# A change to a kernel

A Trainium2 kernel in raw Bass for eight cores. Each change is traced through the code before it is run; then its result is given, and at the end why.

## The inputs

From the reference program:

~~~python
kernel_name = 'mk_seq_postln_d1_jaxref_4096_a620c1'
def setup_inputs(seed: int = 0):
    np.random.seed(seed)
    _w = jnp.asarray
    def _L0_attn_setup():
        import jax, jax.numpy as jnp
        import numpy as np
        from jax import lax
        BLOCK_LEN = 128
        NEG_INF = -1000000000.0
        key = jax.random.key(seed)
        ks = jax.random.split(key, 8)
        N, L, Dm = (2, 8192, 4096)
        W, H, dh = (1024, 16, 64)
        s = lambda fan: 1.0 / np.sqrt(fan)
        return {'inputs': jax.random.normal(ks[0], (N, L, Dm), jnp.float32), 'conv_w': jax.random.normal(ks[1], (3, Dm, 3 * W), jnp.float32) * s(3 * Dm), 'conv_b': jnp.zeros((3 * W,), jnp.float32), 'wq': jax.random.normal(ks[2], (W, H, dh), jnp.float32) * s(W), 'bq': jnp.zeros((H, dh), jnp.float32), 'wk': jax.random.normal(ks[3], (W, H, dh), jnp.float32) * s(W), 'bk': jnp.zeros((H, dh), jnp.float32), 'wv': jax.random.normal(ks[4], (W, H, dh), jnp.float32) * s(W), 'bv': jnp.zeros((H, dh), jnp.float32), 'wo': jax.random.normal(ks[5], (H, dh, W), jnp.float32) * s(H * dh), 'bo': jnp.zeros((W,), jnp.float32), 'proj_w': jax.random.normal(ks[6], (W, Dm), jnp.float32) * s(W), 'proj_b': jnp.zeros((Dm,), jnp.float32)}
    _L0_attn_in = _L0_attn_setup()
    def _L0_ffn_setup():
        import jax, jax.numpy as jnp
        import numpy as np
        B, L, H, Dh, M = (4, 2048, 16, 256, 1024)
        D = H * Dh
        key = jax.random.key(seed)
        kx, ku, kd, kp = jax.random.split(key, 4)
        x = jax.random.normal(kx, (B, L, D), dtype=jnp.float32)
        up = jax.random.normal(ku, (H, Dh, M), dtype=jnp.float32)
        down = jax.random.normal(kd, (H, M, Dh), dtype=jnp.float32)
        perm = jax.random.permutation(kp, D)
        return {'x': x, 'up': up, 'down': down, 'perm': perm}
    _L0_ffn_in = _L0_ffn_setup()
    _d = {
        "L0_attn_inputs": _L0_attn_in["inputs"],
        "L0_attn_conv_w": _L0_attn_in["conv_w"],
        "L0_attn_conv_b": _L0_attn_in["conv_b"],
        "L0_attn_wq": _L0_attn_in["wq"],
        "L0_attn_bq": _L0_attn_in["bq"],
        "L0_attn_wk": _L0_attn_in["wk"],
        "L0_attn_bk": _L0_attn_in["bk"],
        "L0_attn_wv": _L0_attn_in["wv"],
        "L0_attn_bv": _L0_attn_in["bv"],
        "L0_attn_wo": _L0_attn_in["wo"],
        "L0_attn_bo": _L0_attn_in["bo"],
        "L0_attn_proj_w": _L0_attn_in["proj_w"],
        "L0_attn_proj_b": _L0_attn_in["proj_b"],
        "L0_ffn_up": _L0_ffn_in["up"],
        "L0_ffn_down": _L0_ffn_in["down"],
        "L0_ffn_perm": _L0_ffn_in["perm"],
    }
    _x0 = _d["L0_attn_inputs"]
    _d["L0_attn_inputs"] = jax.random.normal(jax.random.fold_in(jax.random.key(seed), 1), (1, 8192, 4096), dtype=_x0.dtype)
    del _x0
    return _d
~~~

## The kernel

This version passes the check below. Parts that the changes do not touch are left out, as marked.

~~~python
import numpy as np
import ml_dtypes
import concourse.bass as bass
import concourse.mybir as mybir
from contextlib import ExitStack
from concourse.bass_utils import run_bass_kernel_spmd
F32 = mybir.dt.float32
BF16 = mybir.dt.bfloat16
I32 = mybir.dt.int32
AF = mybir.ActivationFunctionType
ALU = mybir.AluOpType
AX = mybir.AxisListType
NCORE = 8
T = 1024
D = 4096
W = 1024
H = 16
CO = 3072
NB = 8
NG = 8
GROUPS = ([(c, g) for g in range(NG) for c in (0, 1)]
          + [(c, g) for c in range(2, 23) for g in range(NG)]
          + [(23, g) for g in (4, 5, 6, 7, 1, 2, 3, 0)])
LAST = {c: max(i for i, cg in enumerate(GROUPS) if cg[0] == c) for c in range(24)}
TAIL = len(GROUPS) - NG
EVAC0 = {LAST[c] + 2: c for c in range(23)}
EVAC1 = {LAST[c] + (3 if c else 2): c for c in range(23)}
SEMS = ['cset', 'ck', 'xst0', 'xst1', 'xst2', 'xst3', 'xst4',
        'wst0', 'wst1', 'wst2', 'wld',
        'dve_v', 'dve_t', 'dve_u', 'act_u', 'pe_u', 'act_a', 'dve_ev',
        'dve_const', 'dve_khz',
        'pe_qkv', 'act_qkv',
# ... lines 33 to 43 stand in the diff
    return fold(ap, shape)
def f32(t, o32, *shape):
    n = int(np.prod(shape))
    return fold(t[:, o32:o32 + n], shape)
def fold(ap, shape):
    if len(shape) == 1:
        return ap
    names = [f"d{i}" for i in range(len(shape))]
    return ap.rearrange("p (" + " ".join(names) + ") -> p " + " ".join(names),
                        **{n: s for n, s in zip(names, shape)})
class Mem:
    def __init__(self, nc, ent):
        self.nc = nc
        self.dram(nc)
        sb = lambda n, s, d: ent(nc.sbuf_tensor(n, s, d))
        self.c_ident = sb("c_ident", [128, 128], BF16)
        self.c_mask = sb("c_mask", [128, 128], BF16)
        self.c_perm = sb("c_perm", [128, 32], I32)
        self.c_convb = sb("c_convb", [128, 24], F32)
        self.c_bq = sb("c_bq", [128, 8], F32)
        self.c_bqs = sb("c_bqs", [128, 8], F32)
        self.c_bk = sb("c_bk", [128, 8], F32)
        self.c_bv = sb("c_bv", [128, 8], F32)
        self.c_bvb = sb("c_bvb", [128, 8], BF16)
# ... lines 68 to 83 stand in the diff
        self.wstage = f32(AR, 45056, 3, 3, 512)
        self.U = bf(AR, 49664, 2, 4, 4, 128)
        self.Uf = bf(AR, 49664, 2, 4, 512)
        self.tsum = f32(AR, 51712, 512)
        self.half = sb("half", [128, 512], F32)[:, :]
        self.qh = bf(AR1, 0, 8, 1024)
        self.khLz = f32(AR1, 4096, 4096)
        self.khHz = f32(AR1, 8192, 4096)
# ... lines 92 to 134 stand in the diff
    def dram(self, nc):
# ... lines 136 to 142 stand in the diff
        self.d_wk = ein("wk", [W, W], F32)
        self.d_wv = ein("wv", [W, W], F32)
        self.d_bq = ein("bq", [128, 8], F32)
        self.d_bk = ein("bk", [128, 8], F32)
# ... lines 147 to 171 stand in the diff
        return self.flat[:, pr * 1024:(pr + 1) * 1024]
QKV_SEQ = ([('q', m, tt) for m in range(8) for tt in range(2)]
           + [('k', m, tt) for m in range(8) for tt in range(2)]
           + [('v', b, mh) for b in range(NB) for mh in range(2)])
def tensor_prog(t, M, S):
    for i, (c, g) in enumerate(GROUPS):
        t.wait_ge(S['act_u'], i + 1)
        t.wait_ge(S['dve_u'], i + 1)
        if c < 2:
            t.wait_ge(S['dve_v'], 2 * g + 2)
        elif i == 0 or GROUPS[i - 1][0] != c:
            t.wait_ge(S['dve_ev'], 2 * (c - 1))
        for k in range(4):
            for j, u in enumerate((0, 2, 3, 1)):
                mm = t.matmul(M.bank((c % 2) * 4 + j), M.U[:, i % 2, u, k, :],
                              M.V[:, g * 4 + k, j, :],
                              start=(i % 8 == 0 and k == 0) if c > 1 else (g == 0 and k == 0),
                              stop=(i == LAST[c] and k == 3))
        mm.then_inc(S['pe_u'], 1)
    for i, (kind, a, b) in enumerate(QKV_SEQ):
        if i == 0:
            t.wait_ge(S['wld'], 16)
            t.wait_ge(S['dve_ev'], 46)
        if i == 16:
            t.wait_ge(S['wld'], 32)
        if i == 32:
            t.wait_ge(S['wld'], 48)
# ... lines 199 to 201 left out
        for k in range(8):
            if kind == 'q':
                l, r = M.wq[:, k, a * 128:(a + 1) * 128], M.qkv[:, k, b * 512:(b + 1) * 512]
            elif kind == 'k':
# ... lines 206 to 208 left out
            mm = t.matmul(M.bank(i % 2), l, r, start=(k == 0), stop=(k == 7))
        mm.then_inc(S['pe_qkv'], 1)
    for it in range(16):
# ... lines 212 to 224 left out
        for hl in range(8):
            mm = t.matmul(sc8[:, hl, :], M.c_ident[:, :], M.c_mask[:, :],
                          start=False, stop=(hl % 4 == 3))
        mm.then_inc(S['pe_sc'], 1)
# ... lines 229 to 231 left out
        for hl in range(8):
            mm = t.transpose(M.ptbank[pr][:, hl * 128:(hl + 1) * 128],
                             M.p[:, hl, :], M.c_ident[:, :])
        mm.then_inc(S['pe_tp'], 1)
# ... lines 236 to 239 left out
        for hl in range(8):
            h = hg * 8 + hl
            off = (h % 2) * 64
            mm = t.matmul(ob[off:off + 64, hl // 2, :],
                          M.vh[:, b, h * 64:(h + 1) * 64], M.pT4[:, pr, hl, :],
                          start=True, stop=True,
                          tile_position=(0, 64) if h % 2 else None)
        mm.then_inc(S['pe_o'], 1)
    t.wait_ge(S['act_o'], 16)
    t.wait_ge(S['wld'], 64)
    for mo in range(8):
        for kc in range(8):
            mm = t.matmul(M.PS[:, 1, mo:mo + 1], M.wo[:, kc, mo * 128:(mo + 1) * 128],
                          M.c_bvb[:, kc:kc + 1], start=(kc == 0), stop=(kc == 7))
    mm.then_inc(S['pe_bvwo'], 1)
    for i in range(16):
        m, tt = i // 2, i % 2
        if i == 0:
            t.wait_ge(S['dve_bvwo'], 1)
        if i >= 2:
            t.wait_ge(S['act_wo'], i - 1)
        for c in range(8):
            mm = t.matmul(M.bank(i % 2), M.wo[:, c, m * 128:(m + 1) * 128],
# ... lines 263 to 359 stand in the diff
    v.tensor_copy(M.c_bvb[:, :], M.c_bv[:, :]).then_inc(S['dve_const'], 1)
    xst = [S[f'xst{n}'] for n in range(5)]
    wst = [S[f'wst{n}'] for n in range(3)]
    def inputs(xg):
        v.wait_ge(xst[xg % 5], 16 * (xg // 5 + 1))
        e, o = M.xstage5[:, xg % 5, :, 0, :], M.xstage5[:, xg % 5, :, 1, :]
        e0, e1, o0, o1 = e[:, :, 0:512], e[:, :, 1:513], o[:, :, 0:512], o[:, :, 1:513]
        out = M.V[:, 2 * xg:2 * xg + 2, :, :]
        v.tensor_sub(out[:, :, 0, :], e0, e1)
        v.tensor_add(out[:, :, 1, :], o0, e1)
        v.tensor_sub(out[:, :, 2, :], e1, o0)
        v.tensor_sub(out[:, :, 3, :], o1, o0).then_inc(S['dve_v'], 1)
    nt = 0
    gathered = M.qkv.rearrange("p c (b r n) -> p c b r n", b=8, r=2)
    def half_out(c, sign, r, last_u):
        nonlocal nt
        ps = [M.bank((c % 2) * 4 + j) for j in range(4)]
        v.wait_ge(S['act_a'], c + 1)
        v.wait_ge(S['dve_u'], last_u)
        v.wait_ge(S['dve_ev'], 2 * c + r)
        v.scalar_tensor_tensor(M.tsum, ps[2], sign, M.half,
                               ALU.mult, ALU.add).then_inc(S['dve_t'], 1)
# ... lines 382 to 387 left out
    for i, (c, g) in enumerate(GROUPS):
# ... lines 389 to 394 left out
        if i:
            v.wait_ge(S['dve_u'], i)
# ... lines 397 to 405 left out
        v.tensor_sub(M.Uf[:, i % 2, 3, :], M.tsum, w[:, 2, :]).then_inc(S['dve_u'], 1)
# ... lines 407 to 412 left out
    v.wait_ge(S['pe_u'], TAIL + 6)
    v.memset(M.khHz[0:64, :], 0).then_inc(S['dve_khz'], 1)
    half_out(23, 0.5, 0, len(GROUPS))
    half_out(23, -0.5, 1, len(GROUPS))
    for it in range(16):
        pr = it % 2
        v.wait_ge(S['pe_sc'], it + 1)
        v.reduce_max(M.nmx[:, pr:pr + 1], M.scores(pr), axis=AX.X,
                     negate=True).then_inc(S['dve_red'], 1)
        v.wait_ge(S['act_exp'], it + 1)
        v.reduce_sum(M.ssum8, M.p, axis=AX.X).then_inc(S['dve_soft'], 1)
        v.wait_ge(S['dve_soft'], 2 * it + 1)
        v.reciprocal(M.rec8, M.ssum8).then_inc(S['dve_soft'], 1)
        v.wait_ge(S['dve_soft'], 2 * it + 2)
        for hl in range(8):
            op = v.tensor_scalar(M.p[:, hl, :], M.p[:, hl, :],
                                 M.rec8[:, hl:hl + 1], None, ALU.mult)
        op.then_inc(S['dve_p'], 1)
        v.wait_ge(S['pe_tp'], it + 1)
        if it >= 2:
            v.wait_ge(S['pe_o'], it - 1)
        v.tensor_copy(M.pT2[:, pr, :], M.ptbank[pr]).then_inc(S['dve_pt'], 1)
# ... lines 435 to 508 stand in the diff
        s.wait_ge(S['pe_u'], LAST[c] + 1)
        if c >= 1:
            s.wait_ge(S['dve_ev'], 2 * c)
        s.activation(M.half, M.bank((c % 2) * 4 + 1), AF.Identity,
                     bias=M.c_convb[:, c:c + 1], scale=0.5).then_inc(S['act_a'], 1)
    for i, (c, g) in enumerate(GROUPS):
        s.wait_ge(wst[i % 3], 16 * (i // 3 + 1))
        if i >= 2:
            s.wait_ge(S['pe_u'], i - 1)
        if i == 0:
            s.wait_ge(S['ck'], 144)
        s.activation(M.Uf[:, i % 2, 0:2, :], M.wstage[:, i % 3, 0:2, :],
                     AF.Identity).then_inc(S['act_u'], 1)
        if i in EVAC0:
            half(EVAC0[i])
    half(23)
    s.wait_ge(S['dve_const'], 2)
    for i, (kind, a, b) in enumerate(QKV_SEQ):
        bk, cols = M.bank(i % 2), slice(b * 512, (b + 1) * 512)
        s.wait_ge(S['pe_qkv'], i + 1)
        if kind == 'q':
            op = s.activation(M.qh[:, a, cols], bk, AF.Identity,
                              bias=M.c_bqs[:, a:a + 1], scale=0.125)
        elif kind == 'k':
            s.activation(M.khL[0:64, a, cols], bk[0:64, :], AF.Identity,
                         bias=M.c_bk[0:64, a:a + 1])
            op = s.activation(M.khH[64:128, a, cols], bk[64:128, :], AF.Identity,
                              bias=M.c_bk[64:128, a:a + 1])
        else:
            op = s.activation(M.vh[:, a, cols], bk, AF.Identity)
        op.then_inc(S['act_qkv'], 1)
    pf = M.p.rearrange("p a b -> p (a b)")
    for it in range(16):
        b, hg, pr = it // 2, it % 2, it % 2
        s.wait_ge(S['dve_red'], it + 1)
        if it >= 1:
            s.wait_ge(S['pe_tp'], it)
        s.activation(pf, M.scores(pr), AF.Exp,
                     bias=M.nmx[:, pr:pr + 1]).then_inc(S['act_exp'], 1)
        s.wait_ge(S['pe_o'], it + 1)
        s.activation(M.o[:, hg * 4:(hg + 1) * 4, b * 128:(b + 1) * 128],
                     M.obank(pr), AF.Identity).then_inc(S['act_o'], 1)
    s.wait_ge(S['dve_bvwo'], 1)
    for i in range(16):
        m, tt = i // 2, i % 2
# ... lines 554 to 600 stand in the diff
                     (M.c_bk, M.d_bk), (M.c_bv, M.d_bv), (M.c_bo, M.d_bo),
                     (M.c_projb, M.d_pb)]:
        g.dma_start(dst[:, :], src[:, :]).then_inc(S['ck'], 16)
    wmat = lambda d: d.ap().rearrange("(c p) m -> p c m", p=128)
    for n, (dst, src) in enumerate([(M.wq, M.d_wq), (M.wk, M.d_wk), (M.wv, M.d_wv)]):
        g.wait_ge(S['pe_u'], TAIL + 1 + n)
        if n:
            g.wait_ge(S['wld'], 16 * n)
        g.dma_start(dst, wmat(src)).then_inc(S['wld'], 16)
# ... lines 610 to 663 stand in the diff
    def inputs(xg):
        if xg >= 5:
            y.wait_ge(S['dve_v'], xg - 4)
        y.dma_start(M.xstage5[:, xg % 5, :, :, :], M.xeo[xg, :, :, :, :]).then_inc(xst[xg % 5], 16)
    for i, (c, g) in enumerate(GROUPS):
        if c < 2:
            inputs(2 * g + c)
        if i >= 3:
# ... lines 672 to 689 stand in the diff
    M = Mem(nc, es.enter_context)
    S = {n: es.enter_context(nc.semaphore(n)) for n in SEMS}
    with nc.Block() as block:
        @block.tensor
        def _(t):
            tensor_prog(t, M, S)
        @block.vector
        def _(v):
            vector_prog(v, M, S)
        @block.scalar
        def _(s):
            scalar_prog(s, M, S)
        @block.gpsimd
        def _(g):
            gpsimd_prog(g, M, S)
        @block.sync
        def _(y):
            sync_prog(y, M, S)
    return nc
def kernel(**inputs):
    x = np.ascontiguousarray(
        np.asarray(inputs["L0_attn_inputs"], np.float32).reshape(8192, D))
    gpad = np.zeros((8320, D), np.float32)
    gpad[1:8193] = x
    tok = np.arange(T).reshape(NB, 64, 2).transpose(0, 2, 1).reshape(-1)
    order = tok[:128]
    causal = order[:, None] >= order[None, :]
    mask = np.where(causal, np.float32(0.0), np.float32(-1e9))
    ident = np.eye(128, dtype=ml_dtypes.bfloat16)
    def get(n, *shape):
        return np.asarray(inputs["L0_" + n], np.float32).reshape(*shape)
    def cols(n, c):
        return np.ascontiguousarray(get(n, c, 128).T)
    common = {
        "conv_w": np.ascontiguousarray(
            get("attn_conv_w", 3, NG, 4, 128, 24, 128)[[0, 2, 1]]
            .transpose(4, 1, 3, 0, 2, 5)).reshape(24, NG, 128, 3, 512),
        "conv_b": cols("attn_conv_b", 24),
        "wq": np.ascontiguousarray(get("attn_wq", W, W)),
        "wk": np.ascontiguousarray(get("attn_wk", W, W)),
        "wv": np.ascontiguousarray(get("attn_wv", W, W)),
        "bq": cols("attn_bq", 8),
        "bk": cols("attn_bk", 8),
# ... lines 733 to 742 stand in the diff
    }
    in_maps = []
    for c in range(NCORE):
# ... lines 746 to 757 stand in the diff
~~~

## The check

Each version is built for the chip and then run in the instruction-level simulator with its race detector on. The run must end, and the outputs must be finite and agree with the reference within bounds. A version can fail by a data race, a semaphore race, a deadlock, NaN or inf, wrong values, a read of memory that it has not written, or a refusal by the build. The simulator fills memory that was never written with NaN and refuses most reads of bytes that still belong to an earlier tile.

## Change 1, to the kernel above

~~~diff
--- before.py
+++ after.py
@@ -33,11 +33,25 @@
         'pe_sc', 'dve_red', 'act_exp', 'dve_soft', 'dve_p', 'pe_tp', 'dve_pt',
         'pe_o', 'act_o',
         'pe_bvwo', 'dve_bvwo', 'pe_wo', 'act_wo',
-        'xs0', 'xs1', 'pe_pj', 'dve_s1', 'act_sq', 'pe_st', 'yst0', 'yst1',
-        'dve_ln', 'act_sd', 'pe_bc',
-        'gat0', 'gat1', 'upl0', 'upl1', 'dnl0', 'dnl1', 'sct0', 'sct1',
-        'dve_n', 'dve_yp', 'pe_up', 'act_g', 'pe_dn', 'dve_s2', 'dve_c2',
-        'pe_st2', 's2l0', 's2l1', 'dve_fs', 'dve_fin', 'out0', 'out1']
+        'pw0', 'pw1', 'pw2', 'pw3', 'xs0', 'xs1', 'xs2', 'yst0', 'yst1', 'yst2',
+        'pe_pj', 'dve_s1', 'act_sq', 'pe_st',
+        'act_fq', 'pe_fm', 'pe_fe', 'dve_f', 'act_sd',
+        'dve_n', 'dve_yp', 'pe_up', 'act_g', 'pe_dn', 'dve_s2', 'act_c', 'pe_s2',
+        'dve_lo', 'dve_lt']
+SEMS += [f'wl{n}' for n in range(9)] + [f'gat{n}' for n in range(8)]
+SEMS += [f'sct{n}' for n in range(8)]
+TASKS = [(h, 0) for h in range(H)] + [(h, 1) for h in range(H - 1, -1, -1)]
+NT = len(TASKS)
+NR = 24
+NW = 9
+WSLOT = (4, 5, 8, 0, 1, 2, 3, 6, 7)
+RELOAD = H - NW
+def wslot(t):
+    h, hf = TASKS[t]
+    if hf and h < RELOAD:
+        owner = H - 1 - (RELOAD - 1 - h)
+        return WSLOT[owner % NW], (3 if owner >= NW else 2)
+    return WSLOT[h % NW], (2 if h >= NW else 1)
 def bf(t, o32, *shape):
     n = int(np.prod(shape))
     ap = t[:, o32:o32 + n // 2].bitcast(BF16)
@@ -68,16 +82,15 @@
         self.c_bvwo = sb("c_bvwo", [128, 8], F32)
         self.c_bo = sb("c_bo", [128, 8], F32)
         self.c_projb = sb("c_projb", [128, 32], F32)
-        self.c_onesb = sb("c_onesb", [128, 1], BF16)
-        self.c_onesr = sb("c_onesr", [1, 128], F32)
-        self.c_eps = sb("c_eps", [1, 1], F32)
+        self.c_ones = sb("c_ones", [128, 64], BF16)
+        self.c_onesf = sb("c_onesf", [128, 128], F32)
+        self.c_eps = sb("c_eps", [128, 1], F32)
         AR = sb("AR", [128, 52256], F32)
         AR1 = AR[:, 0:16384]
         AR2 = AR[:, 16384:32768]
         AR3 = AR[:, 32768:45056]
         SC = AR[:, 45056:49152]
         SC2 = AR[:, 49152:50720]
-        SR = AR[:, 50720:52256]
         self.PS = ent(nc.psum_tensor("PS", [128, 8, 512], F32))
         self.V = bf(AR, 0, 32, 4, 512)
         self.xstage5 = f32(AR, 32768, 5, 2, 2, 513)
@@ -92,43 +105,33 @@
         self.khL = bf(AR1, 4096, 8, 1024)
         self.khH = bf(AR1, 8192, 8, 1024)
         self.vh = bf(AR1, 12288, 8, 1024)
-        self.s1 = f32(AR1, 0, 32, 512)
-        self.yp = f32(AR1, 0, 2, 2, 1024)
-        self.ypbf = bf(AR1, 4096, 2, 2, 1024)
-        self.hid = bf(AR1, 6144, 8, 1024)
-        self.s2h = f32(AR1, 10240, 2, 2, 1024)
-        self.sfin = f32(AR1, 0, 2, 2048)
-        self.ofin = f32(AR1, 4096, 2, 2048)
-        self.s2bf = bf(AR2, 0, 2, 2048)
-        self.sq2bf = bf(AR2, 4096, 2, 2048)
+        self.R = f32(AR, 0, NR, 2, 512)
+        self.Wring = bf(AR, 24576, NW, 4096)
+        self.Wup = bf(AR, 24576, NW, 2, 2, 1024)[:, :, 0, :, :]
+        self.Wdn = bf(AR, 24576, NW, 2, 8, 256)[:, :, 1, :, :]
+        self.yp = bf(AR, 43008, 4, 2, 512)
+        self.hid = bf(AR, 45056, 2, 8, 512)
+        self.mean = f32(AR, 49152, 2, 512)
+        self.rstd = f32(AR, 50176, 2, 512)
+        self.sstat = bf(AR, 51200, 2, 2, 512)
+        self.xstage = f32(AR, 45056, 3, 2, 512)
+        self.s1 = f32(AR, 10240, 3, 2, 512)
+        self.s1bf = bf(AR, 13312, 2, 2, 512)
+        self.sqbf = bf(AR, 14336, 2, 2, 512)
         self.wq = bf(AR2, 0, 8, 1024)
         self.wk = bf(AR2, 4096, 8, 1024)
         self.wv = bf(AR2, 8192, 8, 1024)
-        self.pw = bf(AR2, 0, 8, 4096)
+        self.pw = bf(AR2, 0, 4, 8, 1024)
         self.qkv = bf(AR3, 0, 24, 1024)
         self.o = bf(AR3, 0, 8, 1024)
         self.ao = bf(AR3, 4096, 8, 1024)
         self.wo = bf(AR3, 8192, 8, 1024)
-        self.xstage = f32(AR3, 0, 2, 4, 512)
-        self.m_rep = f32(AR3, 8192, 1024)
-        self.A_rep = f32(AR3, 9216, 1024)
-        self.m2bc = f32(AR3, 8192, 2, 512)
-        self.A2bc = f32(AR3, 9216, 2, 512)
-        self.m2rep = f32(AR3, 0, 2048)
-        self.A2rep = f32(AR3, 2048, 2048)
-        self.s1bf = bf(SC, 2048, 2, 512)
-        self.sqbf = bf(SC, 2560, 2, 512)
-        self.up_bf = bf(SC, 0, 2, 2, 1024)
-        self.dn_bf = bf(SC, 2048, 2, 8, 256)
         self.p = bf(SC2, 0, 8, 128)
         self.pT4 = bf(SC2, 512, 2, 8, 128)
         self.pT2 = bf(SC2, 512, 2, 1024)
         self.nmx = f32(SC2, 1536, 8)
         self.ssum8 = f32(SC2, 1544, 8)
         self.rec8 = f32(SC2, 1552, 8)
-        self.slotA = SR[0:1, 0:512]
-        self.slotB = SR[0:1, 512:1024]
-        self.slotC = SR[0:1, 1024:1536]
         self.flat = self.PS[:, :, :].rearrange("p b n -> p (b n)")
         self.ptbank = [self.PS[:, 4, :].bitcast(BF16),
                        self.PS[:, 7, :].bitcast(BF16)]
@@ -136,7 +139,7 @@
         def ein(n, s, d):
             return nc.dram_tensor(n, s, d, kind="ExternalInput")
         self.xeo = ein("xeo", [16, 128, 2, 2, 513], F32)
-        self.xT = ein("xT", [D, T], F32)
+        self.xT = ein("xT", [2, 16, 128, 2, 512], F32)
         self.conv_w = ein("conv_w", [24, NG, 128, 3, 512], F32)
         self.conv_b = ein("conv_b", [128, 24], F32)
         self.d_wq = ein("wq", [W, W], F32)
@@ -147,25 +150,19 @@
         self.d_bv = ein("bv", [128, 8], F32)
         self.d_wo = ein("wo", [W, W], F32)
         self.d_bo = ein("bo", [128, 8], F32)
-        self.d_pw = ein("proj_w", [W, D], F32)
+        self.d_pw = ein("proj_w", [4, 128, 8, 1024], F32)
         self.d_pb = ein("proj_b", [128, 32], F32)
-        self.d_up = ein("up", [H, 256, 1024], F32)
-        self.d_dn = ein("down", [H, 1024, 256], F32)
+        self.d_ffn = ein("ffn", [H, 128, 4096], F32)
         self.d_perm = ein("perm", [128, 32], I32)
         self.d_mask = ein("mask", [128, 128], BF16)
         self.d_ident = ein("ident", [128, 128], BF16)
-        self.out_fm = nc.dram_tensor("out_fm", [D, T], F32, kind="ExternalOutput")
-        self.y_sc = nc.dram_tensor("y_sc", [D, T], F32, kind="Internal")
-        self.s2_sc = nc.dram_tensor("s2_sc", [D, T], F32, kind="Internal")
-        rows = lambda t: t.ap().rearrange("(c p) n -> p c n", p=128)
-        self.xT_r = rows(self.xT)
-        self.y_r = rows(self.y_sc)
-        self.s2_r = rows(self.s2_sc)
-        self.out_r = rows(self.out_fm)
+        self.out = [nc.dram_tensor(f"out{n}", [D, 512], F32, kind="ExternalOutput")
+                    for n in range(2)]
+        self.y = [nc.dram_tensor(f"y{n}", [D, 512], F32, kind="Internal")
+                  for n in range(2)]
+        self.y_r = [t.ap().rearrange("(c p) n -> p c n", p=128) for t in self.y]
     def bank(self, b):
         return self.PS[:, b, :]
-    def row(self, b):
-        return self.PS[0:1, b, :]
     def obank(self, pr):
         return self.PS[:, 6 if pr else 5, :].rearrange("p (j n) -> p j n", j=4)
     def scores(self, pr):
@@ -263,97 +260,104 @@
                           M.o[:, c, tt * 512:(tt + 1) * 512],
                           start=(c == 0), stop=(c == 7))
         mm.then_inc(S['pe_wo'], 1)
-    t.wait_ge(S['wld'], 80)
+    def fin_mean(k, bank):
+        t.wait_ge(S['act_fq'], k + 1)
+        t.matmul(M.bank(bank), M.c_onesf[0:64, :], M.half[0:64, :],
+                 start=True, stop=True).then_inc(S['pe_fm'], 1)
+    def fin_sq(k, bank):
+        if bank == 7:
+            t.wait_ge(S['dve_f'], 4 * k + 1)
+        t.matmul(M.bank(bank), M.c_onesf[64:128, :], M.half[64:128, :],
+                 start=True, stop=True).then_inc(S['pe_fe'], 1)
+    def colsums(s, q, first, last):
+        for j in range(2):
+            t.matmul(M.PS[0:64, 6, :], M.c_ones[:, :], s[:, j, :],
+                     start=(first and j == 0), stop=(last and j == 1))
+        for j in range(2):
+            mm = t.matmul(M.PS[64:128, 6, :], M.c_ones[:, :], q[:, j, :],
+                          start=(first and j == 0), stop=(last and j == 1),
+                          tile_position=(0, 64))
+        return mm
+    def stats(p):
+        t.wait_ge(S['act_sq'], p + 1)
+        if p == 16:
+            t.wait_ge(S['act_fq'], 1)
+        colsums(M.s1bf[:, p % 2, :, :], M.sqbf[:, p % 2, :, :],
+                p % 16 == 0, p % 16 == 15).then_inc(S['pe_st'], 1)
     t.wait_ge(S['act_wo'], 16)
     t.wait_ge(S['cset'], 3)
-    for tt in range(2):
-        def stats(pn):
-            t.wait_ge(S['act_sq'], tt * 32 + pn + 1)
-            t.matmul(M.row(2), M.c_onesb[:, :], M.s1bf[:, pn % 2, :],
-                     start=(pn == 0), stop=(pn == 31))
-            t.matmul(M.row(3), M.c_onesb[:, :], M.sqbf[:, pn % 2, :],
-                     start=(pn == 0), stop=(pn == 31)).then_inc(S['pe_st'], 1)
-        for n in range(32):
-            fn = tt * 32 + n
-            if fn >= 2:
-                t.wait_ge(S['dve_s1'], fn - 1)
-            for k in range(8):
-                mm = t.matmul(M.bank(fn % 2), M.pw[:, k, n * 128:(n + 1) * 128],
-                              M.ao[:, k, tt * 512:(tt + 1) * 512],
-                              start=(k == 0), stop=(k == 7))
-            mm.then_inc(S['pe_pj'], 1)
-            if n >= 2:
-                stats(n - 2)
-        stats(30)
-        stats(31)
-        t.wait_ge(S['dve_ln'], 8 * tt + 6)
-        t.matmul(M.bank(4), M.c_onesr[:, :], M.slotA, start=True, stop=True)
-        t.matmul(M.bank(5), M.c_onesr[:, :], M.slotB, start=True,
-                 stop=True).then_inc(S['pe_bc'], 1)
-    upl, dnl = [S['upl0'], S['upl1']], [S['dnl0'], S['dnl1']]
-    def stats2(hs, m):
-        q, ch, tt = m // 4, (m // 2) % 2, m % 2
-        if m == 0:
-            t.wait_ge(S['dve_c2'], hs + 1)
-        src = M.s2bf if q == 0 else M.sq2bf
-        mm = t.matmul(M.row(4 + 2 * q + tt), M.c_onesb[:, :],
-                      src[:, hs % 2, ch * 1024 + tt * 512:ch * 1024 + (tt + 1) * 512],
-                      start=(hs == 0 and ch == 0), stop=(hs == H - 1 and ch == 1))
-        if m == 7:
-            mm.then_inc(S['pe_st2'], 1)
-    for h in range(H):
-        for m in range(8):
-            mf = h * 8 + m
-            if m == 0:
-                t.wait_ge(upl[h % 2], 16 * (h // 2 + 1))
-                t.wait_ge(S['dve_yp'], h + 1)
-                if h >= 1:
-                    t.wait_ge(S['dve_s2'], 2 * h)
-            if mf >= 2:
-                t.wait_ge(S['act_g'], mf - 1)
-            for tt in range(2):
+    for i in range(64):
+        hf, n = i // 32, i % 32
+        if hf == 0 and n % 8 == 0:
+            t.wait_ge(S[f'pw{n // 8}'], 16)
+        if i >= 4:
+            t.wait_ge(S['dve_s1'], i - 3)
+        for k in range(8):
+            mm = t.matmul(M.bank(i % 4), M.pw[:, n // 8, k, (n % 8) * 128:(n % 8 + 1) * 128],
+                          M.ao[:, k, hf * 512:(hf + 1) * 512],
+                          start=(k == 0), stop=(k == 7))
+        mm.then_inc(S['pe_pj'], 1)
+        if i % 2 and i >= 5:
+            stats((i - 5) // 2)
+        if i == 39:
+            fin_mean(0, 4)
+            fin_sq(0, 5)
+    def up(n):
+        slot, load = wslot(n)
+        t.wait_ge(S[f'wl{slot}'], 16 * load)
+        t.wait_ge(S['dve_yp'], n + 1)
+        if n == 0:
+            t.wait_ge(S['dve_s1'], 64)
+        for mp in range(4):
+            turn = 4 * n + mp
+            if turn >= 2:
+                t.wait_ge(S['act_g'], turn - 1)
+            for m in range(2):
+                col = (2 * mp + m) * 128
                 for kc in range(2):
-                    mm = t.matmul(M.bank((m % 2) * 2 + tt),
-                                  M.up_bf[:, h % 2, kc, m * 128:(m + 1) * 128],
-                                  M.ypbf[:, h % 2, kc, tt * 512:(tt + 1) * 512],
+                    mm = t.matmul(M.bank(2 * (turn % 2) + m),
+                                  M.Wup[:, slot, kc, col:col + 128], M.yp[:, n % 4, kc, :],
                                   start=(kc == 0), stop=(kc == 1))
             mm.then_inc(S['pe_up'], 1)
-            if h >= 1:
-                stats2(h - 1, m)
-        t.wait_ge(S['act_g'], h * 8 + 8)
-        t.wait_ge(dnl[h % 2], 16 * (h // 2 + 1))
+    def down(n):
+        slot, _ = wslot(n)
+        t.wait_ge(S['act_g'], 4 * n + 4)
+        if n == 0:
+            t.wait_ge(S['dve_f'], 3)
+        else:
+            t.wait_ge(S['dve_s2'], n)
         for dh in range(2):
-            for tt in range(2):
-                for mc in range(8):
-                    mm = t.matmul(M.bank(dh * 2 + tt),
-                                  M.dn_bf[:, h % 2, mc, dh * 128:(dh + 1) * 128],
-                                  M.hid[:, mc, tt * 512:(tt + 1) * 512],
-                                  start=(mc == 0), stop=(mc == 7))
-            mm.then_inc(S['pe_dn'], 1)
-    for m in range(8):
-        stats2(H - 1, m)
-    t.wait_ge(S['dve_s2'], 2 * H)
-    for tt in range(2):
-        t.wait_ge(S['dve_ln'], 16 + 8 * tt + 6)
-        t.matmul(M.bank(tt * 2), M.c_onesr[:, :], M.slotA, start=True, stop=True)
-        t.matmul(M.bank(tt * 2 + 1), M.c_onesr[:, :], M.slotB, start=True,
-                 stop=True).then_inc(S['pe_bc'], 1)
-def row_stats(v, M, S, k, row_s, row_q, dst_m, dst_a, bc_m, bc_a):
-    ln, n0 = S['dve_ln'], 8 * k
-    v.tensor_copy(M.slotA, row_s).then_inc(ln, 1)
-    v.tensor_copy(M.slotB, row_q).then_inc(ln, 1)
-    v.wait_ge(ln, n0 + 1)
-    v.tensor_scalar_mul(M.slotA, M.slotA, 1.0 / D).then_inc(ln, 1)
-    v.wait_ge(ln, n0 + 3)
-    v.tensor_mul(M.slotC, M.slotA, M.slotA).then_inc(ln, 1)
-    v.wait_ge(ln, n0 + 4)
-    v.scalar_tensor_tensor(M.slotB, M.slotB, 1.0 / D, M.slotC,
-                           ALU.mult, ALU.subtract).then_inc(ln, 1)
-    v.wait_ge(S['act_sd'], k + 1)
-    v.reciprocal(M.slotB, M.slotC).then_inc(ln, 1)
-    v.wait_ge(S['pe_bc'], k + 1)
-    v.tensor_copy(dst_m, bc_m).then_inc(ln, 1)
-    v.tensor_copy(dst_a, bc_a).then_inc(ln, 1)
+            for mc in range(8):
+                mm = t.matmul(M.bank(4 + dh), M.Wdn[:, slot, mc, dh * 128:(dh + 1) * 128],
+                              M.hid[:, n % 2, mc, :], start=(mc == 0), stop=(mc == 7))
+        mm.then_inc(S['pe_dn'], 1)
+    def stats2(n):
+        t.wait_ge(S['act_c'], n + 1)
+        if n % 16 == 0:
+            t.wait_ge(S['act_fq'], 2 + n // 16)
+        colsums(M.sstat[:, 0, :, :], M.sstat[:, 1, :, :],
+                n % 16 == 0, n % 16 == 15).then_inc(S['pe_s2'], 1)
+    up(0)
+    stats(30)
+    stats(31)
+    for n in range(NT):
+        if n + 1 < NT:
+            up(n + 1)
+        if n == 1:
+            fin_sq(1, 7)
+        if n == 17:
+            fin_mean(2, 7)
+        down(n)
+        if n == 0:
+            fin_mean(1, 7)
+        if n == 17:
+            fin_sq(2, 7)
+        if n >= 1:
+            stats2(n - 1)
+    stats2(NT - 1)
+    t.wait_ge(S['act_g'], 4 * NT)
+    fin_mean(3, 0)
+    fin_sq(3, 1)
 def vector_prog(v, M, S):
     v.wait_ge(S['ck'], 144)
     v.tensor_scalar_mul(M.c_bqs[:, :], M.c_bq[:, :], 0.125).then_inc(S['dve_const'], 1)
@@ -435,74 +439,83 @@
     v.wait_ge(S['pe_bvwo'], 1)
     v.scalar_tensor_tensor(M.c_bvwo[:, :], M.PS[:, 1, 0:8], 1.0, M.c_bo[:, :],
                            ALU.mult, ALU.add).then_inc(S['dve_bvwo'], 1)
-    xs = [S['xs0'], S['xs1']]
-    for tt in range(2):
-        if tt == 1:
-            v.wait_ge(S['yst0'], 16 * 8)
-            v.wait_ge(S['yst1'], 16 * 8)
-        for n in range(32):
-            fn, gi = tt * 32 + n, tt * 8 + n // 4
-            v.wait_ge(S['pe_pj'], fn + 1)
-            v.wait_ge(xs[gi % 2], 16 * (gi // 2 + 1))
-            v.scalar_tensor_tensor(M.s1[:, n, :], M.bank(fn % 2),
-                                   M.c_projb[:, n:n + 1],
-                                   M.xstage[:, (n // 4) % 2, n % 4, :],
-                                   ALU.add, ALU.add).then_inc(S['dve_s1'], 1)
-        v.wait_ge(S['pe_st'], 32 * (tt + 1))
-        row_stats(v, M, S, tt, M.row(2), M.row(3),
-                  M.m_rep[:, tt * 512:(tt + 1) * 512],
-                  M.A_rep[:, tt * 512:(tt + 1) * 512], M.bank(4), M.bank(5))
-    gat, sct = [S['gat0'], S['gat1']], [S['sct0'], S['sct1']]
-    def norm(h):
-        n0 = 4 * h
-        v.wait_ge(gat[h % 2], 32 * (h // 2 + 1))
-        if h == 0:
-            v.wait_ge(S['dve_ln'], 16)
-        if h >= 2:
-            v.wait_ge(S['pe_up'], 8 * (h - 1))
-        for j in range(2):
-            y = M.yp[:, h % 2, j, :]
-            v.tensor_sub(y, y, M.m_rep).then_inc(S['dve_n'], 1)
-            v.wait_ge(S['dve_n'], n0 + 2 * j + 1)
-            v.tensor_mul(y, y, M.A_rep).then_inc(S['dve_n'], 1)
-        v.wait_ge(S['dve_n'], n0 + 4)
-        v.tensor_copy(M.ypbf[:, h % 2, :, :], M.yp[:, h % 2, :, :]).then_inc(S['dve_yp'], 1)
-    norm(0)
-    for h in range(H):
-        if h + 1 < H:
-            norm(h + 1)
-        for dh in range(2):
-            v.wait_ge(S['pe_dn'], 2 * h + dh + 1)
-            if dh == 0 and h >= 2:
-                v.wait_ge(sct[h % 2], 32 * (h // 2))
-            v.tensor_add(M.s2h[:, h % 2, dh, :], M.flat[:, dh * 1024:(dh + 1) * 1024],
-                         M.yp[:, h % 2, dh, :]).then_inc(S['dve_s2'], 1)
-        if h >= 2:
-            v.wait_ge(S['pe_st2'], h - 1)
-        v.wait_ge(S['dve_s2'], 2 * h + 2)
-        sf = M.s2h[:, h % 2, :, :].rearrange("p a b -> p (a b)")
-        v.tensor_copy(M.s2bf[:, h % 2, :], sf)
-        v.tensor_mul(M.sq2bf[:, h % 2, :], sf, sf).then_inc(S['dve_c2'], 1)
-    for tt in range(2):
-        if tt == 0:
-            v.wait_ge(S['pe_st2'], H)
-        row_stats(v, M, S, 2 + tt, M.row(4 + tt), M.row(6 + tt),
-                  M.m2bc[:, tt, :], M.A2bc[:, tt, :],
-                  M.bank(tt * 2), M.bank(tt * 2 + 1))
-    v.wait_ge(S['dve_ln'], 32)
-    m2, A2 = M.m2bc.rearrange("p a b -> p (a b)"), M.A2bc.rearrange("p a b -> p (a b)")
-    for j in range(2):
-        v.tensor_copy(M.m2rep[:, j * 1024:(j + 1) * 1024], m2).then_inc(S['dve_fs'], 1)
-        v.tensor_copy(M.A2rep[:, j * 1024:(j + 1) * 1024], A2).then_inc(S['dve_fs'], 1)
-    v.wait_ge(S['dve_fs'], 4)
-    s2l, outs = [S['s2l0'], S['s2l1']], [S['out0'], S['out1']]
-    for q in range(16):
-        v.wait_ge(s2l[q % 2], 16 * (q // 2 + 1))
-        if q >= 2:
-            v.wait_ge(outs[q % 2], 16 * (q // 2))
-        v.tensor_sub(M.ofin[:, q % 2, :], M.sfin[:, q % 2, :], M.m2rep).then_inc(S['dve_fs'], 1)
-        v.wait_ge(S['dve_fs'], 5 + q)
-        v.tensor_mul(M.ofin[:, q % 2, :], M.ofin[:, q % 2, :], M.A2rep).then_inc(S['dve_fin'], 1)
+    two = lambda ap: ap.unsqueeze(1).broadcast_to([128, 2, 512])
+    def fin(k, bank_m, bank_e):
+        mean, rstd = M.mean[:, k % 2, :], M.rstd[:, k % 2, :]
+        v.wait_ge(S['pe_fm'], k + 1)
+        v.tensor_copy(mean, M.bank(bank_m)).then_inc(S['dve_f'], 1)
+        v.wait_ge(S['dve_f'], 4 * k + 1)
+        v.tensor_mul(rstd, mean, mean).then_inc(S['dve_f'], 1)
+        v.wait_ge(S['pe_fe'], k + 1)
+        v.wait_ge(S['dve_f'], 4 * k + 2)
+        v.tensor_sub(rstd, M.bank(bank_e), rstd).then_inc(S['dve_f'], 1)
+    def fin_rstd(k):
+        rstd = M.rstd[:, k % 2, :]
+        v.wait_ge(S['act_sd'], k + 1)
+        v.reciprocal(rstd, rstd).then_inc(S['dve_f'], 1)
+    def norm(n):
+        hf = n // 16
+        r = M.R[:, n % NR, :, :]
+        v.wait_ge(S[f'gat{n % 8}'], 32 * (n // 8 + 1))
+        v.wait_ge(S['dve_f'], 4 * hf + 4)
+        v.tensor_sub(r, r, two(M.mean[:, hf, :])).then_inc(S['dve_n'], 1)
+        v.wait_ge(S['dve_n'], 2 * n + 1)
+        v.tensor_mul(r, r, two(M.rstd[:, hf, :])).then_inc(S['dve_n'], 1)
+        if n >= 4:
+            v.wait_ge(S['pe_up'], 4 * (n - 3))
+        v.wait_ge(S['dve_n'], 2 * n + 2)
+        v.tensor_copy(M.yp[:, n % 4, :, :], r).then_inc(S['dve_yp'], 1)
+    def add(n):
+        r = M.R[:, n % NR, :, :]
+        v.wait_ge(S['pe_dn'], n + 1)
+        v.wait_ge(S['dve_yp'], n + 1)
+        v.tensor_add(r, M.PS[:, 4:6, :], r).then_inc(S['dve_s2'], 1)
+    def lnout(u):
+        hf = u // 16
+        r = M.R[:, u % NR, :, :]
+        v.wait_ge(S['act_c'], u + 1)
+        v.wait_ge(S['dve_s2'], u + 1)
+        v.wait_ge(S['dve_f'], 4 * (2 + hf) + 4)
+        v.tensor_sub(r, r, two(M.mean[:, hf, :])).then_inc(S['dve_lt'], 1)
+        v.wait_ge(S['dve_lt'], u + 1)
+        v.tensor_mul(r, r, two(M.rstd[:, hf, :])).then_inc(S['dve_lo'], 1)
+    for i in range(64):
+        p, j = i // 2, i % 2
+        v.wait_ge(S['pe_pj'], i + 1)
+        v.wait_ge(S[f'xs{p % 3}'], 16 * (p // 3 + 1))
+        if j == 0 and p >= 3:
+            v.wait_ge(S[f'yst{p % 3}'], 16 * (p // 3))
+            v.wait_ge(S['act_sq'], p - 2)
+        v.scalar_tensor_tensor(M.s1[:, p % 3, j, :], M.bank(i % 4),
+                               M.c_projb[:, i % 32:i % 32 + 1], M.xstage[:, p % 3, j, :],
+                               ALU.add, ALU.add).then_inc(S['dve_s1'], 1)
+        if i == 42:
+            fin(0, 4, 5)
+        if i == 46:
+            fin_rstd(0)
+        if i in (50, 54, 58):
+            norm((i - 50) // 4)
+    for n in range(NT):
+        add(n)
+        if n == 1:
+            fin(1, 7, 7)
+        if n == 3:
+            fin_rstd(1)
+        if n == 17:
+            fin(2, 7, 7)
+        if n == 18:
+            fin_rstd(2)
+        if n + 3 < NT:
+            norm(n + 3)
+        if n >= 19:
+            lnout(n - 19)
+    lnout(13)
+    lnout(14)
+    lnout(15)
+    fin(3, 0, 1)
+    fin_rstd(3)
+    for u in range(16, NT):
+        lnout(u)
 def scalar_prog(s, M, S):
     wst = [S[f'wst{n}'] for n in range(3)]
     def half(c):
@@ -554,47 +567,60 @@
         s.wait_ge(S['pe_wo'], i + 1)
         s.activation(M.ao[:, m, tt * 512:(tt + 1) * 512], M.bank(i % 2),
                      AF.Identity, bias=M.c_bvwo[:, m:m + 1]).then_inc(S['act_wo'], 1)
-    xs = [S['xs0'], S['xs1']]
-    def xload(tt, grp):
-        gi = tt * 8 + grp
-        if gi == 0:
-            s.wait_ge(S['pe_wo'], 16)
-        if gi >= 2:
-            s.wait_ge(S['dve_s1'], 4 * (gi - 2) + 4)
-        s.dma_start(M.xstage[:, grp % 2, :, :],
-                    M.xT_r[:, grp * 4:(grp + 1) * 4,
-                           tt * 512:(tt + 1) * 512]).then_inc(xs[gi % 2], 16)
-    for tt in range(2):
-        xload(tt, 0)
-        xload(tt, 1)
-        for n in range(32):
-            fn = tt * 32 + n
-            s.wait_ge(S['dve_s1'], fn + 1)
+    def fin_copy(k):
+        if k < 2:
+            s.wait_ge(S['pe_st'], 16 * (k + 1))
+        else:
+            s.wait_ge(S['pe_s2'], 16 * (k - 1))
+        if k >= 1:
+            s.wait_ge(S['pe_fe'], k)
+        s.activation(M.half, M.bank(6), AF.Identity,
+                     scale=1.0 / (64 * D)).then_inc(S['act_fq'], 1)
+    def fin_sqrt(k):
+        rstd = M.rstd[:, k % 2, :]
+        s.wait_ge(S['dve_f'], 4 * k + 3)
+        s.activation(rstd, rstd, AF.Sqrt, bias=M.c_eps[:, :]).then_inc(S['act_sd'], 1)
+    for p in range(32):
+        s.wait_ge(S['dve_s1'], 2 * p + 2)
+        if p >= 2:
+            s.wait_ge(S['pe_st'], p - 1)
+        s.activation(M.s1bf[:, p % 2, :, :], M.s1[:, p % 3, :, :], AF.Identity)
+        s.activation(M.sqbf[:, p % 2, :, :], M.s1[:, p % 3, :, :],
+                     AF.Square).then_inc(S['act_sq'], 1)
+        if p == 16:
+            fin_copy(0)
+        if p == 21:
+            fin_sqrt(0)
+    def gelu(n):
+        for mp in range(4):
+            s.wait_ge(S['pe_up'], 4 * n + mp + 1)
             if n >= 2:
-                s.wait_ge(S['pe_st'], tt * 32 + n - 1)
-            s.activation(M.s1bf[:, n % 2, :], M.s1[:, n, :], AF.Identity)
-            s.activation(M.sqbf[:, n % 2, :], M.s1[:, n, :],
-                         AF.Square).then_inc(S['act_sq'], 1)
-            if n % 4 == 3 and n // 4 + 2 < 8:
-                xload(tt, n // 4 + 2)
-        s.wait_ge(S['dve_ln'], 8 * tt + 5)
-        s.activation(M.slotC, M.slotB, AF.Sqrt, bias=M.c_eps[:, :]).then_inc(S['act_sd'], 1)
-    for h in range(H):
-        for m in range(8):
-            s.wait_ge(S['pe_up'], h * 8 + m + 1)
-            s.activation(M.hid[:, m, :],
-                         M.flat[:, (m % 2) * 1024:(m % 2 + 1) * 1024],
+                s.wait_ge(S['pe_dn'], n - 1)
+            s.activation(M.hid[:, n % 2, 2 * mp:2 * mp + 2, :],
+                         M.PS[:, 2 * (mp % 2):2 * (mp % 2) + 2, :],
                          AF.Gelu).then_inc(S['act_g'], 1)
-    for tt in range(2):
-        s.wait_ge(S['dve_ln'], 16 + 8 * tt + 5)
-        s.activation(M.slotC, M.slotB, AF.Sqrt, bias=M.c_eps[:, :]).then_inc(S['act_sd'], 1)
-    for q in range(1, 16, 2):
-        s.wait_ge(S['dve_fin'], q + 1)
-        s.dma_start(M.out_r[:, 2 * q:2 * q + 2, :],
-                    M.ofin[:, 1, :].rearrange("p (c n) -> p c n", c=2)).then_inc(S['out1'], 16)
+    gelu(0)
+    fin_copy(1)
+    for n in range(NT):
+        if n == 17:
+            fin_copy(2)
+        if n + 1 < NT:
+            gelu(n + 1)
+        if n == 2:
+            fin_sqrt(1)
+        if n == 18:
+            fin_sqrt(2)
+        s.wait_ge(S['dve_s2'], n + 1)
+        if n >= 1:
+            s.wait_ge(S['pe_s2'], n)
+        s.activation(M.sstat[:, 0, :, :], M.R[:, n % NR, :, :], AF.Identity)
+        s.activation(M.sstat[:, 1, :, :], M.R[:, n % NR, :, :],
+                     AF.Square).then_inc(S['act_c'], 1)
+    fin_copy(3)
+    fin_sqrt(3)
 def gpsimd_prog(g, M, S):
-    g.memset(M.c_onesb[:, :], 1.0).then_inc(S['cset'], 1)
-    g.memset(M.c_onesr[:, :], 1.0).then_inc(S['cset'], 1)
+    g.memset(M.c_ones[:, :], 1.0).then_inc(S['cset'], 1)
+    g.memset(M.c_onesf[:, :], 1.0).then_inc(S['cset'], 1)
     g.memset(M.c_eps[:, :], 1e-5).then_inc(S['cset'], 1)
     for dst, src in [(M.c_ident, M.d_ident), (M.c_mask, M.d_mask),
                      (M.c_perm, M.d_perm), (M.c_convb, M.conv_b), (M.c_bq, M.d_bq),
@@ -610,54 +636,65 @@
     g.wait_ge(S['pe_qkv'], 48)
     g.wait_ge(S['wld'], 48)
     g.dma_start(M.wo, wmat(M.d_wo)).then_inc(S['wld'], 16)
-    g.wait_ge(S['wld'], 64)
-    g.dma_start(M.pw.rearrange("p c (u n) -> p c u n", u=2),
-                M.d_pw.ap().rearrange("(c p) (u n) -> p c u n", p=128,
-                                      u=2)).then_inc(S['wld'], 16)
-    gat, upl = [S['gat0'], S['gat1']], [S['upl0'], S['upl1']]
-    dnl, sct = [S['dnl0'], S['dnl1']], [S['sct0'], S['sct1']]
-    g.wait_ge(S['yst0'], 16 * 16)
-    g.wait_ge(S['yst1'], 16 * 16)
-    g.wait_ge(S['pe_st'], 64)
-    def loads(h):
-        if h >= 2:
-            g.wait_ge(S['dve_s2'], 2 * (h - 1))
+    for n in range(4):
+        g.dma_start(M.pw[:, n, :, :], M.d_pw[n, :, :, :]).then_inc(S[f'pw{n}'], 16)
+    def weights(n):
+        slot, _ = wslot(n)
+        g.dma_start(M.Wring[:, slot, :], M.d_ffn[TASKS[n][0], :, :]).then_inc(S[f'wl{slot}'], 16)
+    def gather(n):
+        h, hf = TASKS[n]
+        if n >= 8:
+            g.wait_ge(S['dve_yp'], n - 7)
+        if n >= NR:
+            g.wait_ge(S[f'sct{(n - NR) % 8}'], 32 * ((n - NR) // 8 + 1))
         for j in range(2):
             g.indirect_dma_start(
-                M.yp[:, h % 2, j, :], None, M.y_sc[:, :],
+                M.R[:, n % NR, j, :], None, M.y[hf][:, :],
                 bass.IndirectOffsetOnAxis(ap=M.c_perm[:, 2 * h + j:2 * h + j + 1], axis=0)
-            ).then_inc(gat[h % 2], 16)
-        if h >= 2:
-            g.wait_ge(S['pe_up'], 8 * (h - 1))
-        g.dma_start(M.up_bf[:, h % 2, :, :],
-                    M.d_up.ap()[h].rearrange("(c p) m -> p c m", p=128)).then_inc(upl[h % 2], 16)
-        if h >= 2:
-            g.wait_ge(S['pe_dn'], 2 * (h - 1))
-        g.dma_start(M.dn_bf[:, h % 2, :, :],
-                    M.d_dn.ap()[h].rearrange("(c p) m -> p c m", p=128)).then_inc(dnl[h % 2], 16)
-    def scatter(h):
-        g.wait_ge(S['dve_s2'], 2 * h + 2)
+            ).then_inc(S[f'gat{n % 8}'], 16)
+    def scatter(u):
+        h, hf = TASKS[u]
+        g.wait_ge(S['dve_lo'], u + 1)
+        if u >= 8:
+            g.wait_ge(S[f'sct{u % 8}'], 32 * (u // 8))
         for j in range(2):
             g.indirect_dma_start(
-                M.s2_sc[:, :],
+                M.out[hf][:, :],
                 bass.IndirectOffsetOnAxis(ap=M.c_perm[:, 2 * h + j:2 * h + j + 1], axis=0),
-                M.s2h[:, h % 2, j, :], None).then_inc(sct[h % 2], 16)
-    loads(0)
-    loads(1)
-    for h in range(H):
-        if h >= 1:
-            scatter(h - 1)
-        if h + 2 < H:
-            loads(h + 2)
-    scatter(H - 1)
-    s2l = [S['s2l0'], S['s2l1']]
-    g.wait_ge(sct[0], 32 * 8)
-    g.wait_ge(sct[1], 32 * 8)
-    for q in range(16):
-        if q >= 2:
-            g.wait_ge(S['dve_fin'], q - 1)
-        g.dma_start(M.sfin[:, q % 2, :].rearrange("p (c n) -> p c n", c=2),
-                    M.s2_r[:, 2 * q:2 * q + 2, :]).then_inc(s2l[q % 2], 16)
+                M.R[:, u % NR, j, :], None).then_inc(S[f'sct{u % 8}'], 16)
+    g.wait_ge(S['pe_wo'], 16)
+    weights(0)
+    weights(1)
+    weights(2)
+    for n in range(3):
+        g.wait_ge(S[f'yst{n}'], 16 * (6 if n == 0 else 5))
+    for n in range(8):
+        gather(n)
+    g.wait_ge(S['pe_pj'], 56)
+    weights(3)
+    weights(4)
+    g.wait_ge(S['pe_pj'], 64)
+    for n in range(5, 9):
+        weights(n)
+    for n in range(3):
+        g.wait_ge(S[f'yst{n}'], 16 * (11 if n < 2 else 10))
+    g.wait_ge(S['pe_st'], 32)
+    for n in range(NT):
+        g.wait_ge(S['pe_dn'], n + 1)
+        if n + NW < H:
+            weights(n + NW)
+        if n >= 16 and n - 16 < RELOAD:
+            weights(n + NW)
+        if n + 8 < NT and n < 16:
+            gather(n + 8)
+        if n >= 19:
+            scatter(n - 19)
+        if 20 <= n and n + 4 < NT:
+            gather(n + 4)
+    for u in range(13, NT):
+        scatter(u)
+    for n in range(8):
+        g.wait_ge(S[f'sct{n}'], 32 * 4)
 def sync_prog(y, M, S):
     xst = [S[f'xst{n}'] for n in range(5)]
     wst = [S[f'wst{n}'] for n in range(3)]
@@ -672,18 +709,22 @@
             y.wait_ge(S['act_u'], i - 2)
             y.wait_ge(S['dve_u'], i - 2)
         y.dma_start(M.wstage[:, i % 3, :, :], M.conv_w[c, g, :, :, :]).then_inc(wst[i % 3], 16)
-    yst = [S['yst0'], S['yst1']]
-    for tt in range(2):
-        for n in range(1, 32, 2):
-            y.wait_ge(S['dve_s1'], tt * 32 + n + 1)
-            y.dma_start(M.y_r[:, n - 1:n + 1, tt * 512:(tt + 1) * 512],
-                        M.s1[:, n - 1:n + 1, :]).then_inc(yst[(n // 2) % 2], 16)
-    for q in range(0, 16, 2):
-        y.wait_ge(S['dve_fin'], q + 1)
-        y.dma_start(M.out_r[:, 2 * q:2 * q + 2, :],
-                    M.ofin[:, 0, :].rearrange("p (c n) -> p c n", c=2)).then_inc(S['out0'], 16)
-    y.wait_ge(S['out0'], 16 * 8)
-    y.wait_ge(S['out1'], 16 * 8)
+    def residual(p):
+        if p >= 3:
+            y.wait_ge(S['dve_s1'], 2 * (p - 2))
+        y.dma_start(M.xstage[:, p % 3, :, :],
+                    M.xT[p // 16, p % 16, :, :, :]).then_inc(S[f'xs{p % 3}'], 16)
+    y.wait_ge(S['act_u'], len(GROUPS))
+    y.wait_ge(S['dve_u'], len(GROUPS))
+    for p in range(3):
+        residual(p)
+    for p in range(32):
+        if p + 3 < 32:
+            residual(p + 3)
+        y.wait_ge(S['dve_s1'], 2 * p + 2)
+        c = 2 * (p % 16)
+        y.dma_start(M.y_r[p // 16][:, c:c + 2, :],
+                    M.s1[:, p % 3, :, :]).then_inc(S[f'yst{p % 3}'], 16)
 def build_nc():
     nc = bass.Bass("TRN2", target_bir_lowering=False)
     es = ExitStack()
@@ -733,10 +774,13 @@
         "bv": cols("attn_bv", 8),
         "wo": np.ascontiguousarray(get("attn_wo", W, W)),
         "bo": cols("attn_bo", 8),
-        "proj_w": np.ascontiguousarray(get("attn_proj_w", W, D)),
+        "proj_w": np.ascontiguousarray(
+            get("attn_proj_w", 8, 128, 4, 1024).transpose(2, 1, 0, 3)),
         "proj_b": cols("attn_proj_b", 32),
-        "up": np.ascontiguousarray(get("ffn_up", H, 256, 1024)),
-        "down": np.ascontiguousarray(get("ffn_down", H, 1024, 256)),
+        "ffn": np.ascontiguousarray(np.concatenate(
+            [get("ffn_up", H, 2, 128, 1024).transpose(0, 2, 1, 3).reshape(H, 128, 2048),
+             get("ffn_down", H, 8, 128, 256).transpose(0, 2, 1, 3).reshape(H, 128, 2048)],
+            axis=2)),
         "perm": np.ascontiguousarray(np.asarray(inputs["L0_ffn_perm"], np.int32).reshape(32, 128).T),
         "mask": mask.astype(ml_dtypes.bfloat16),
         "ident": ident,
@@ -746,12 +790,13 @@
         m = dict(common)
         xc = gpad[c * T:c * T + 1026].reshape(513, 2, 16, 2, 128)
         m["xeo"] = np.ascontiguousarray(xc.transpose(2, 4, 3, 1, 0))
-        m["xT"] = np.ascontiguousarray(x[c * T + tok].T)
+        xt = x[c * T + tok].reshape(2, 512, 16, 2, 128)
+        m["xT"] = np.ascontiguousarray(xt.transpose(0, 2, 4, 3, 1))
         in_maps.append(m)
     nc = build_nc()
     res = run_bass_kernel_spmd(nc, in_maps, core_ids=list(range(NCORE)))
-    parts = [res.results[c]["out_fm"] for c in range(NCORE)]
     full = np.empty((8192, D), np.float32)
     for c in range(NCORE):
-        full[c * T + tok] = parts[c].T
+        for n in range(2):
+            full[c * T + tok[n * 512:(n + 1) * 512]] = res.results[c][f"out{n}"].T
     return full.reshape(1, 8192, D)
~~~

### Trace

1. The hunks, in order.
 - Semaphores: new names for projection, LayerNorm and FFN; `TASKS` (32 tasks: half 0 ascending, half 1 descending), `wslot`.
 - Constants: `c_ones`, `c_onesf`, `c_eps` [128,1].
 - `AR` views: `R`, `Wring`, `yp`, `hid`, `mean`, `rstd`, `sstat`, `xstage`, `s1`, `s1bf`, `sqbf`, `pw`.
 - DRAM: `xT`, `proj_w`, `ffn`, `y0/y1`, `out0/out1`.
 - tensor_prog: projection on banks 0-3, column sums in bank 6, `fin_mean`/`fin_sq` in banks 4, 5, 7, 0, 1, FFN `up`/`down`.
 - vector_prog: `fin`, `norm`, `add`, `lnout`. scalar_prog: `fin_copy`, `fin_sqrt`, `gelu`, stat casts.
 - gpsimd_prog: `weights`, `gather`, `scatter`. sync_prog: `residual`, y stores. Host: layouts.

2. Map of `AR` in words. `R` 0-24576, `Wring` 24576-43008, `yp` to 45056, `hid` to 49152, `mean` to 50176, `rstd` to 51200, `sstat` to 52224, inside 52256. Overlays: `s1` is R slots 10-12, `s1bf` 13, `sqbf` 14; `pw` 16384-32768 is R slots 16-23 plus ring slots 0-3; `o` is ring 4-5, `ao` 6-7, `wo` 8 plus `yp`; `xstage` 45056-48128 lies in `hid` and in the old `wstage`.

3. Does `residual(0)` overwrite weights still being staged? It follows `y.wait_ge(S['act_u'], len(GROUPS))` and the same on `dve_u`, so both readers of `wstage` are finished. `hid` is next: `up(0)` waits `dve_s1` 64, so no `gelu` writes before the last `xstage` read.

4. Ring loads. `weights(0..2)` go to slots 4, 5, 8 after `pe_wo` 16, when `o` and `wo` are dead. Slots 0, 1 are quarter 2 of `pw` (n 16-23); the last reader is i=55, covered by `pe_pj` 56. The rest wait 64. Reload: task 25 is h=6, owner 15, index 6, load 3; task 16 used index 6, and `pe_dn` 17 precedes the load. The counts agree.

5. Stores and gathers. Half 0 stores are p=0..15: six on yst0, five on each of the others, matching `6 if n == 0 else 5`. Totals 11, 11, 10 match too. Store p completes before `s1[p%3]` is rewritten through `v.wait_ge(S[f'yst{p % 3}'], 16 * (p // 3))`, so two stores never share a count in flight. Gathers 0-7 fill words 0-8192, dead after attention; gathers 8-23 come after all yst and `pe_st` 32.

6. Column sums. `colsums` writes bank 6 at partitions 0-63 and 64-127. Could one `start` clear the other? The Trainium skill's PSUM page puts the clear on bank × written quadrants, and these quadrants differ. `stats(16)` restarts the bank after `act_fq` 1, so the scalar read has ended.

7. First statistics round, k=0. `stats(15)` runs at i=35, giving `pe_st` 16; scalar p=16 then does `fin_copy(0)`, `act_fq` 1. Tensor at i=39 issues `fin_mean(0, 4)` and `fin_sq(0, 5)`; bank is not 7, so no `dve_f` wait. Vector at i=42 runs `fin(0, 4, 5)`: `dve_f` 1, 2, 3. Scalar p=21 needs `dve_s1` 44, then `act_sd` 1; vector at i=46 gives `dve_f` 4. This round has no cycle. Norms 0-2 at i=50, 54, 58 need gathers that depend only on half-0 stores.

8. FFN start. Tensor: `up(0)`, `stats(30)`, `stats(31)`, then n=0: `up(1)`, `down(0)`, `fin_mean(1, 7)`. Scalar after the p loop: `gelu(0)`, `fin_copy(1)` (`pe_st` 32, `pe_fe` 1), giving `act_fq` 2, then `gelu(1)`. `down(0)` needs `act_g` 4 and `dve_f` 3, both reached. `pe_dn` becomes 1: its increment is outside the `dh` loop, one per task. Vector: `add(0)`, `norm(3)`. `fin_mean(1, 7)` has `act_fq` 2, so `pe_fm` becomes 2.

9. Trip n=1, by hand. Tensor order: `up(2)`, then `if n == 1: fin_sq(1, 7)`, then `down(1)`. `up(2)` needs `dve_yp` 3 (norm(2) at i=58) and `act_g` up to 10, from `gelu(2)` at scalar n=1, which follows the n=0 casts on `dve_s2` 1; all are met. Then `fin_sq(1, 7)` has `if bank == 7: t.wait_ge(S['dve_f'], 4 * k + 1)`, that is `dve_f` ≥ 5.

10. Who takes `dve_f` from 4 to 5? Only `fin` and `fin_rstd` increment it, and the next in vector order is the first copy of `fin(1, 7, 7)`. Vector's trip n=1 begins with `add(n)` and only then `if n == 1: fin(1, 7, 7)`. `add(1)` has `v.wait_ge(S['pe_dn'], n + 1)`, that is `pe_dn` ≥ 2. The value 2 comes only from `down(1)`, which stands behind `fin_sq(1, 7)` on the tensor queue. Tensor waits for vector, vector for tensor: a closed cycle.

11. Could another path break it? `pe_dn` is incremented in `down` alone. `dve_f` cannot have a spare count: k=0 gave exactly four, and `fin_rstd(1)` is at vector n=3, later still. Each engine's stream waits in program order, so `down(1)` cannot pass the blocked wait. The later round shows the contrast: at n=17 `fin_mean(2, 7)` is before `down(17)` and `fin_sq(2, 7)` after it, so `add(17)` can proceed before `dve_f` 9 is needed.

12. Remaining places. Last round k=3 uses banks 0 and 1, so no `dve_f` wait, and `act_g` 128 frees them. Gather 24 at gpsimd n=20 waits scatter 0, issued at n=19 after `lnout(0)`; that closes. `fin_sq` reads `half[64:128, :]` with `tile_position` unset; the Trainium skill's TensorE page ties the row tile to the operands' start partition, and how the builder fills it in is not printed.

13. Weighing: the overlays and counts checked before task 1 hold by the quoted waits, so no earlier race is found. The cycle at task 1 does not depend on timing; it is met on every schedule once `up(2)` is done. The forecast is a hang, with the tensor engine at `dve_f` ≥ 5 and the vector engine at `pe_dn` ≥ 2.

Verdict before the run: it deadlocks (chance of passing: 3 in 100).

### Result

The version deadlocked.

~~~text
DeadlockException: Deadlock detected!
simulate(): machine quiescent with 5 timeline(s) still parked — deadlock:
  Core 0: DVE waits for PE, PE waits for DVE.
  Core 0: DVE is stuck at I-9438 (EventSemaphore, just before kernel.py:472): pe_dn (Sem158) is 1 and must be >= 2. PE I-5618 (Matmult, kernel.py:331) would add 1, but comes 19 instructions after I-5599, where PE is stuck; 30 more instructions would add to it.
  Core 0: PE is stuck at I-5599 (EventSemaphore, just before kernel.py:270): dve_f (Sem152) is 4 and must be >= 5. DVE I-9442 (TensorCopy, kernel.py:446) would add 1, but comes 4 instructions after I-9438, where DVE is stuck; 11 more instructions would add to it.
  Core 0: ACT is stuck at I-11011 (EventSemaphore, just before kernel.py:616): dve_s2 (Sem159) is 1 and must be >= 2. DVE I-9440 (TensorTensor, kernel.py:472) would add 1, but comes 2 instructions after I-9438, where DVE is stuck; 30 more instructions would add to it.
  Core 0: SP is stuck at I-12679 (EventSemaphore, just after kernel.py:726): barrier_Pool_Activation_PE_DVE_SP_release (Sem97) is 0 and must be >= 1. PL I-12682 (EventSemaphore) would add 4, but comes 362 instructions after I-11582, where PL is stuck.
  Core 0: PL is stuck at I-11582 (EventSemaphore, just before kernel.py:643): pe_dn (Sem158) is 1 and must be >= 2. PE I-5618 (Matmult, kernel.py:331) would add 1, but comes 19 instructions after I-5599, where PE is stuck; 30 more instructions would add to it.
~~~

## Trying a fix

Steps 9 and 10 found it: PE at `dve_f` 4 of 5 is `fin_sq(1, 7)`; DVE at `pe_dn` 1 of 2 is `add(1)`, before `fin(1, 7, 7)`. `fin_sq(1, 7)` must follow `down(1)`, as round 2 already does; ACT, PL and SP only follow.

~~~diff
--- before.py
+++ after.py
@@ -344,6 +344,4 @@
         if n + 1 < NT:
             up(n + 1)
-        if n == 1:
-            fin_sq(1, 7)
         if n == 17:
             fin_mean(2, 7)
@@ -351,4 +349,6 @@
         if n == 0:
             fin_mean(1, 7)
+        if n == 1:
+            fin_sq(1, 7)
         if n == 17:
             fin_sq(2, 7)
~~~

`down(1)` now brings `pe_dn` to 2, so `add(1)` runs and the copy in `fin(1, 7, 7)` brings `dve_f` to 5 before `fin_sq(1, 7)` needs it. Its `pe_fe` 2 then frees the subtraction. Counts, banks and space are unchanged, and rounds 2 and 3 close when recounted. The risk left is a fault behind the hang, such as the row tile of `fin_sq` on partitions 64 to 127, or a race in the FFN overlays; neither shows in the recount. Chance of passing: 84 in 100.

The patched version passed the check.

The run confirms that the patch cures the fault: with `fin_sq(1, 7)` behind `down(1)` the check passes; the patched version was not run on a chip. "`fin_sq(1, 7)` must follow `down(1)`" is too strong: `fin(1, 7, 7)` could instead stand before `add(1)`, as its copy needs `fin_mean(1, 7)`, issued after `down(0)`. The patch gives up issuing this matmul ahead of `down(1)`.

## Why change 1 failed

The messages show the rule: an engine's queue passes no wait, so two queues that each wait for an increment behind the other's wait never move. Before the change each statistics round was finished outside the FFN loop, after a half of the projection or after the last head, so no wait on `dve_ln` stood between two `pe_dn` increments.

A chip would hang too (not run): the Trainium skill's page on hangs names unsatisfiable semaphore waits as a cause.

The trace in hindsight. Steps 9, 10 and 11 decided it and hold. Step 11 read the k=2 round rightly: PE meets `dve_f` 9 only after `down(17)`, so `add(17)` is free.

The `tile_position` doubt of step 12 rested on builder behaviour that is not printed. The pass of the patched version shows that the values of `fin_sq` are accepted in the simulator; it does not settle the chip. The overlay, ring and gather counts of steps 2 to 5 recount correctly, and the patched version leaves those lines alone.

To carry over. When statistics work is slotted between pipelined tasks on several in-order engines, list for each inserted wait which instruction supplies the count and what stands ahead of it on that engine, at the exact trip number on both sides.
